# A change to a kernel

A Trainium2 kernel in raw Bass. Each change is traced through the code before it is run; then its result is given, and at the end why.

## The inputs

From the reference program:

~~~python
kernel_name = 'mk_seq_preln_d1_jaxref_r8_1b211a'
~~~

The reference program's inputs, by name, type and shape:

~~~text
L0_attn_out: float32 [8, 512, 128]
L0_attn_W_write: float32 [128, 128]
L0_attn_W_read: float32 [128, 128]
L0_attn_W_alpha: float32 [1, 128]
L0_attn_W_beta: float32 [1, 128]
L0_attn_A_log: float32 [1]
L0_attn_dt_bias: float32 [1]
L0_ffn_Wr: float32 [128, 8]
L0_ffn_br: float32 [8]
L0_ffn_W1: float32 [8, 128, 512]
L0_ffn_b1: float32 [8, 512]
L0_ffn_W2: float32 [8, 512, 128]
L0_ffn_b2: float32 [8, 128]
~~~

## The kernel

This version passes the check below. Parts that the changes do not touch are left out, as marked.

~~~python
from contextlib import ExitStack
import concourse.bass as bass
from concourse import mybir
P = 128
TILES = 4
LEVELS = 7
LN_EPS = 1e-5
TOP_P = 0.8
X_SCALE = 16.0
FAR = 1e30
RSQRT_SEED = float(0x5F3759DF)
ALU = mybir.AluOpType
ACT = mybir.ActivationFunctionType
AX_X = mybir.AxisListType.X
F32 = mybir.dt.float32
F16 = mybir.dt.float16
BF16 = mybir.dt.bfloat16
I32 = mybir.dt.int32
RMAX = bass.bass_isa.ReduceOp.max
def preln_layer(nc, x_in, W_write, W_read, W_alpha, W_beta, A_log, dt_bias, Wr, br, W1, b1, W2, b2, out):
    B, T, D = x_in.shape
    E, _, F = W1.shape
    N = T // P
    H = B // TILES
    G = N * B
    FB = F // P
# ... lines 27 to 31 left out
    with ctx:
        def sb(name, shape, dt=F32):
            return ctx.enter_context(nc.sbuf_tensor(name, shape, dt))
        def sem(name):
            return ctx.enter_context(nc.semaphore(name))
        x_all = sb("x_all", [P, N, B, D])
        rkT_all = sb("rkT_all", [P, B, 1 + T])
        w1f = sb("w1f", [P, E, F])
        w2f = sb("w2f", [P, E, FB, D])
        w1p = sb("w1p", [P, 2, E, F], F16)
# ... lines 42 to 60 left out
        after = sb("after", [P, P])
# ... lines 62 to 72 left out
        wmax = sb("wmax", [P, 8])
        wsq = sb("wsq", [P, 4])
        rk = [sb(f"rk{h}", [P, TILES, D]) for h in range(H)]
        wkx = [sb(f"wkx{h}", [P, TILES, P + 1]) for h in range(H)]
# ... lines 77 to 81 left out
        V = [sb(f"V{h}", [P, TILES, D]) for h in range(H)]
        LT = [sb(f"LT{h}", [P, TILES, P]) for h in range(H)]
        intraT = [sb(f"intraT{h}", [P, TILES, P]) for h in range(H)]
        X = [sb(f"X{h}", [P, TILES, P]) for h in range(H)]
        XT = [sb(f"XT{h}", [P, TILES, P]) for h in range(H)]
        Tn = [sb(f"Tn{h}", [P, TILES, P]) for h in range(H)]
        R = [sb(f"R{h}", [P, TILES, D]) for h in range(H)]
        vnew = [sb(f"vnew{h}", [P, TILES, D]) for h in range(H)]
        oT = [sb(f"oT{h}", [P, TILES, P]) for h in range(H)]
        S = [sb(f"S{h}", [P, TILES, D]) for h in range(H)]
        xn = rk
        xp = [sb(f"xp{h}", [P, 2, TILES, P], F16) for h in range(H)]
        w2words = w2f[:, :, :, :].rearrange("p e c d -> p (e c d)")
        squares = (w2p[:, :, :, :, :].rearrange("p a e c d -> p (a e c d)").bitcast(F32),
                   w1p[:, :, :, :].rearrange("p a e f -> p (a e f)").bitcast(F32))
        hf = [w2words[:, 512 * i:512 * (i + 1)] for i in range(2)]
        hp = [w1f[:, E // 2 * i:E // 2 * (i + 1), :].rearrange("p e f -> p (e f)").bitcast(F16).rearrange(
            "p (a c t) -> p a c t", a=2, c=FB) for i in range(2)]
        mst = sb("mst", [P, TILES, 6])
# ... lines 101 to 113 left out
        bank = [ctx.enter_context(nc.psum_tensor(f"bank{i}", [P, 512], F32)) for i in range(8)]
        tl = lambda b: bank[b][:, :].rearrange("p (t c) -> p t c", t=TILES)
        def gq(bk):
            return [bank[b][:, 0:2 * (P + 1)].rearrange("p (t c) -> p t c", t=2) for b in bk[1:3]]
        ATT = (0, 1, 2)
        ATT_FIRST = ((0, 1, 2), (4, 5, 6))
        PREP, UP, DOWN = 3, (4, 5), (6, 7)
        TURN = (3, 4)
        ZC = (3, 7)
        zc = lambda b, lo, hi: bank[ZC[b]][:, 2 * lo:2 * hi].rearrange("p (g c) -> p c g", c=2)
        sums = lambda b, k, lo, hi: bank[ZC[b]][:, 2 * G + k * (hi - lo):2 * G + (k + 1) * (hi - lo)]
        PART = ((0, B), (B, G))
        x_landed = [sem(f"x_landed{n}") for n in range(N)]
        small_landed = sem("small_landed")
        w1_landed, w2_landed = sem("w1_landed"), sem("w2_landed")
        ident_ready, tri_ready, consts = sem("ident_ready"), sem("tri_ready"), sem("consts")
        pool_link, dve_link, act_link = sem("pool_link"), sem("dve_link"), sem("act_link")
# ... lines 131 to 137 left out
        base_ready = sem("base_ready")
        scale_ready, w_squares, small_scaled = sem("scale_ready"), sem("w_squares"), sem("small_scaled")
        att = [{k: sem(f"att{h}_{k}") for k in
                ("wkx", "ldU", "wkT_ps", "wkt", "gq_ps", "B_ps", "expB", "D_ps", "dec", "rkd", "V_ps", "V", "WS_ps",
# ... lines 142 to 148 left out
        def done(n, h, per=1, k=0):
            return n * (H * per) + (h * per + k + 1)
        def nth(n, per=1, k=0):
            return n * per + (k + 1)
# ... lines 153 to 156 left out
        NSMALL = 10
        UNITS = E * FB
        DOWN_LAG, GATHER_LAG = FB + 1, 2 * FB + 1
        FIRST_ROUTER = ((7, 8), (9, 10, 11), (12, 13), (14, 15), (16, 17), (18, 19, 20, 21), (22, 23, 24, 25, 26))
        LATER = {7: (0,), 8: (1, 2), 9: (3, 4), **{s + 5: (s,) for s in range(5, 27)}}
        T_AT = [6 + 2 * k for k in range(1, LEVELS)]
        TURN_AT = [t + 2 for t in T_AT[:-1]]
        @block.sync
        def _(sp):
# ... lines 166 to 170 left out
            for n in range(1, N):
                sp.dma_start(x_all[:, n, :, :], x_v[n]).then_inc(x_landed[n], 16)
            sp.dma_start(w1f[:, :, :], W1.rearrange("e h f -> h e f")).then_inc(w1_landed, 16)
            for e in range(E):
                sp.dma_start(w2f[:, e, :, :], W2[e].rearrange("(c p) h -> p c h", p=P)).then_inc(w2_landed, 16)
            with sp.Fori(0, N) as n:
                for h in range(H):
# ... lines 178 to 182 left out
        def _(pool):
            count = [0]
            def link(ins):
                count[0] += 1
                ins.then_inc(pool_link, 1)
                pool.wait_ge(pool_link, count[0])
            link(pool.memset(ident[:, :], 0.0))
            pool.affine_select(out=ident[:, :], in_=ident[:, :], compare_op=ALU.not_equal, fill=1.0, base=0,
                               pattern=[[-1, P]], channel_multiplier=1).then_inc(ident_ready, 1)
            pool.memset(rkT_all[:, :, 0:1], 0.0).then_inc(zero_done, 1)
# ... lines 193 to 196 left out
            link(pool.memset(after[:, :], 1.0))
            pool.affine_select(out=upto[:, :], in_=upto[:, :], compare_op=ALU.is_ge, fill=0.0, base=0,
                               pattern=[[1, P]], channel_multiplier=-1)
            pool.affine_select(out=after[:, :], in_=after[:, :], compare_op=ALU.is_gt, fill=0.0, base=0,
                               pattern=[[-1, P]], channel_multiplier=1).then_inc(tri_ready, 1)
            pool.memset(ones_b[:, :], 1.0)
# ... lines 203 to 206 left out
            link(pool.memset(join[:, :, :], 0.0))
            pool.affine_select(out=ident_b[:, :], in_=ident_b[:, :], compare_op=ALU.not_equal, fill=1.0, base=0,
                               pattern=[[-1, P]], channel_multiplier=1)
            pool.affine_select(out=after_b[:, :], in_=after_b[:, :], compare_op=ALU.is_gt, fill=0.0, base=0,
                               pattern=[[-1, P]], channel_multiplier=1)
            pool.affine_select(out=far_b[:, :], in_=far_b[:, :], compare_op=ALU.is_gt, fill=-FAR, base=0,
                               pattern=[[1, P]], channel_multiplier=-1)
            pool.affine_select(out=ge_tri[:, :, :], in_=ge_tri[:, :, :], compare_op=ALU.is_ge, fill=0.0, base=0,
                               pattern=[[1, E], [-1, E]], channel_multiplier=0)
            v0 = join[:, 0, :].rearrange("p (c s) -> p c s", s=2)[:, :, 1]
            pool.affine_select(out=v0, in_=v0, compare_op=ALU.not_equal, fill=-1.0, base=0,
                               pattern=[[-2, P // 2]], channel_multiplier=1)
            for k in range(1, LEVELS):
                b = 1 << k
                v = join[:, k, :].rearrange("p (c s w) -> p c s w", s=2, w=b)[:, :, 0, :]
                link(pool.memset(v, -1.0))
                link(pool.affine_select(out=v, in_=v, compare_op=ALU.is_ge, fill=0.0, base=-b,
                                        pattern=[[-2 * b, P // (2 * b)], [0, b]], channel_multiplier=1))
                last = pool.affine_select(out=v, in_=v, compare_op=ALU.is_ge, fill=0.0, base=2 * b - 1,
                                          pattern=[[2 * b, P // (2 * b)], [0, b]], channel_multiplier=-1)
            last.then_inc(consts, 1)
            for h in range(H):
                pool.memset(S[h][:, :, :], 0.0).then_inc(zero_done, 1)
            def log_decays(n, h):
                for q in range(3):
                    ins = pool.tensor_tensor(ldU[h][:, q, :, :], upto[:, :].unsqueeze(1).to_broadcast([P, TILES, P]),
                                             bc(ldp[:, q, bass.ds(n * B + TILES * h, TILES)], P), ALU.mult)
                ins.then_inc(att[h]["ldU"], 1)
            def keys(n, h):
                a = att[h]
                pool.wait_ge(a["x1"], nth(n))
                pool.tensor_copy(wkx[h][:, :, :],
                                 rkT_all[:, TILES * h:TILES * h + TILES, bass.ds(n * P, P + 1)]).then_inc(a["wkx"], 1)
                log_decays(n, h)
            def decayed(n, h):
                pool.wait_ge(att[h]["expB"], nth(n))
                pool.tensor_tensor(rkd[h][:, :, :], wkx[h][:, :, 1:P + 1], expB[h][:, :, :],
                                   ALU.mult).then_inc(att[h]["rkd"], 1)
            def first_level(n, h):
                a = att[h]
                pool.wait_ge(a["LT"], nth(n))
                pool.tensor_tensor(Tn[h][:, :, :], LT[h][:, :, :],
                                   join[:, 0, :].unsqueeze(1).to_broadcast([P, TILES, P]), ALU.mult).then_inc(a["tmp0"], 1)
                pool.wait_ge(a["tmp0"], nth(n))
                pool.tensor_tensor(XT[h][:, :, :], Tn[h][:, :, :],
                                   ident[:, :].unsqueeze(1).to_broadcast([P, TILES, P]), ALU.add).then_inc(a["XT0"], 1)
# ... lines 253 to 259 left out
            KEYS_AFTER = E - 1
# ... lines 261 to 278 left out
        def _(act):
# ... lines 280 to 291 left out
            def keep_rkT(n, h):
                act.wait_ge(rkT_ps, done(n, h))
                src = tl(TURN[h] if n == 0 else TURN[0])
                if n == 0:
                    act.activation(wkx[h][:, :, 1:P + 1], src, ACT.Copy).then_inc(att[h]["wkx"], 1)
                first = P - 1 if n == 0 else 0
                act.activation(rkT_all[:, TILES * h:TILES * h + TILES, n * P + 1 + first:n * P + P + 1], src[:, :, first:P],
                               ACT.Copy).then_inc(rkT_sb, 1)
            def base(n, h, i):
                act.activation(xg(n, h)[:, i, :], xg(n, h)[:, i, :], ACT.Identity, scale=col(sc["one"], n, h, i),
                               bias=col(sc["nmr"], n, h, i)).then_inc(base_ready, 1)
            def gates_exp(p):
                lo, hi = PART[p]
                act.wait_ge(exp_in, 2 * p + 2)
                act.activation(s2["u"][:, :, lo:hi], s2["n"][:, :, lo:hi], ACT.Exp).then_inc(act_link, 1)
                act.activation(sc["num"][:, lo:hi], sc["mb"][:, lo:hi], ACT.Exp).then_inc(exp_out, 1)
                act.wait_ge(act_link, 2 + p)
                act.activation(sc["la"][:, lo:hi], s2["u"][:, 0, lo:hi], ACT.Ln, bias=1.0).then_inc(exp_out, 1)
            def decays_exp(p):
                lo, hi = PART[p]
                act.wait_ge(cum_ps, 3 * p + 3)
                for k, name in enumerate(("dexp", "ced", "tail")):
                    act.activation(sc[name][:, lo:hi], sums(p, k, lo, hi), ACT.Exp).then_inc(exp_out, 1)
            for h in range(H):
                keep_rkT(0, h)
            gates_exp(0)
            decays_exp(0)
            act.wait_ge(cols_ready, 1)
            def scaled(dst, bk, name, n, h):
                for i in range(TILES):
                    ins = act.activation(dst[h][:, i, :], tl(bk)[:, i, :], ACT.Copy, scale=col(sc[name], n, h, i))
                return ins
            def att_keys(n, h, bk):
                act.wait_ge(att[h]["wkT_ps"], nth(n))
                scaled(wkt, bk[0], "tail", n, h).then_inc(att[h]["wkt"], 1)
            def att_expB(n, h, bk):
                act.wait_ge(att[h]["B_ps"], nth(n))
                act.activation(expB[h][:, :, :], tl(bk[0]), ACT.Exp).then_inc(att[h]["expB"], 1)
            def att_dec(n, h, bk):
                act.wait_ge(att[h]["D_ps"], nth(n))
                act.activation(dec[h][:, :, :], tl(bk[0]), ACT.Exp).then_inc(att[h]["dec"], 1)
            def att_v(n, h, bk):
                act.wait_ge(att[h]["V_ps"], nth(n))
                scaled(V, bk[0], "nrm", n, h).then_inc(att[h]["V"], 1)
            def att_x0(n, h, bk):
                act.wait_ge(att[h]["X0_ps"], nth(n))
                act.activation(X[h][:, :, :], tl(bk[2]), ACT.Copy).then_inc(att[h]["X0"], 1)
            def att_xt(n, h, bk, k):
                act.wait_ge(att[h]["turn_ps"], nth(n, LEVELS - 2, k - 1))
                act.activation(XT[h][:, :, :], tl(bk[2]), ACT.Copy).then_inc(att[h]["XT"], 1)
            def att_vnew(n, h, bk):
                act.wait_ge(att[h]["VN_ps"], nth(n))
                scaled(vnew, bk[0], "beta", n, h).then_inc(att[h]["vnew"], 1)
            def att_oT(n, h, bk):
                act.wait_ge(att[h]["OT_ps"], nth(n))
                act.activation(oT[h][:, :, :], tl(bk[2]), ACT.Copy).then_inc(att[h]["oT"], 1)
            def weight_squares(k, w):
                half = E * F // 2
                for i in range(2):
                    act.activation(squares[k][:, i * half:(i + 1) * half], w[:, i * half:(i + 1) * half], ACT.Square,
                                   accum_out=wsq[:, 2 * k + i:2 * k + i + 1]).then_inc(w_squares, 1)
            def high_1(e):
                act.activation(w1p[:, 0, e, :], w1f[:, e, :], ACT.Copy, scale=wmax[:, 4:5]).then_inc(w1_hi, 1)
            def high_2(e):
                act.activation(w2p[:, 0, e, :, :], w2f[:, e, :, :], ACT.Copy, scale=wmax[:, 5:6]).then_inc(w2_hi, 1)
                act.activation(w2f[:, e, :, :], w2f[:, e, :, :], ACT.Copy, scale=wmax[:, 5:6]).then_inc(w2_hi, 1)
            BASE_AT = (9, 11, 13, 15)
            def att_at(u, n, h):
                bk = ATT
                if u == 0:
                    att_keys(n, h, bk)
                if u == 1:
                    att_expB(n, h, bk)
                if u == 3:
                    att_dec(n, h, bk)
                if u == 4:
                    att_v(n, h, bk)
                if u == 7:
                    att_x0(n, h, bk)
                if u in TURN_AT:
                    att_xt(n, h, bk, TURN_AT.index(u) + 1)
                if u in BASE_AT:
                    base(n, h, BASE_AT.index(u))
                if u == 20:
                    att_vnew(n, h, bk)
                if u == 21:
                    att_oT(n, h, bk)
            def prep_at(u, n, h):
                if u == 5:
                    act.wait_ge(m["xnT_ps"], done(n, h))
                    act.activation(xp[h][:, 0, :, :], tl(PREP), ACT.Copy, scale=X_SCALE).then_inc(m["xhi"], 1)
                if u == 10:
                    act.wait_ge(m["lg"], done(n, h))
                    act.activation(pe_[:, :, :], lg[:, :, :], ACT.Exp).then_inc(m["e"], 1)
                if u == 22:
                    act.wait_ge(m["gT_ps"], done(n, h))
                    act.activation(gT[h][:, :, :], bank[PREP][0:E, :].rearrange("p (t c) -> p t c", t=TILES),
                                   ACT.Copy).then_inc(m["gT"], 1)
            def slot(moe, prep, attn, before):
                n, h = moe
                for u in range(UNITS):
                    e, c = divmod(u, FB)
                    act.wait_ge(m["up_ps"], done(n, h, UNITS, u))
                    act.wait_ge(m["hlo"], done(n, h, UNITS, u))
                    act.activation(hf[u % 2], bank[UP[u % 2]][:, :], ACT.Relu, bias=b1s[:, e, c:c + 1]).then_inc(m["hf"], 1)
                    if c == 0:
                        act.wait_ge(m["dn_ps"], done(n, h, E, e))
                    act.activation(hp[e % 2][:, 0, c, :], bank[UP[u % 2]][:, :], ACT.Relu,
                                   bias=b1s[:, e, c:c + 1]).then_inc(m["hhi"], 1)
                    if attn:
                        att_at(u, *attn)
                    if before is None:
                        for stage in FIRST_ROUTER[u] if u < len(FIRST_ROUTER) else ():
                            prep_at(stage, *moe)
                    if prep:
                        for stage in (u,) if before else LATER.get(u, ()):
                            prep_at(stage, *prep)
            for stage in (att_keys, att_expB, att_dec, att_v):
                for h in range(H):
                    stage(0, h, ATT_FIRST[h])
            act.wait_ge(w1_landed, 16)
            att_x0(0, 0, ATT_FIRST[0])
            weight_squares(0, w1f[:, :, :].rearrange("p e f -> p (e f)"))
            att_x0(0, 1, ATT_FIRST[1])
            act.wait_ge(w2_landed, 16 * E)
            weight_squares(1, w2words)
            keep_rkT(1, 0)
            act.wait_ge(rk_made, H)
            for k in range(1, LEVELS - 1):
                for h in range(H):
                    att_xt(0, h, ATT_FIRST[h], k)
                if k == 1:
                    keep_rkT(1, 1)
                    keep_rkT(2, 0)
                    for i in range(TILES):
                        base(0, 0, i)
                if k == 2:
                    keep_rkT(2, 1)
                    keep_rkT(3, 0)
                    act.wait_ge(scale_ready, 3)
                    act.wait_ge(w_squares, 4)
                    high_1(0)
                    high_1(1)
                if k == 3:
                    keep_rkT(3, 1)
                    high_1(2)
                    high_2(0)
                    high_1(3)
                if k == 4:
                    gates_exp(1)
                    high_2(1)
                    high_1(4)
                    high_2(2)
                if k == 5:
                    decays_exp(1)
                    high_1(5)
            att_vnew(0, 0, ATT_FIRST[0])
            high_1(6)
            high_2(3)
            high_1(7)
            att_oT(0, 0, ATT_FIRST[0])
            high_2(4)
            for i in range(TILES):
                base(0, 1, i)
            att_vnew(0, 1, ATT_FIRST[1])
            high_2(5)
            att_oT(0, 1, ATT_FIRST[1])
            high_2(6)
            prep_at(5, 0, 0)
            high_2(7)
            act.nop().then_inc(m["hhi"], 2)
            act.wait_ge(w1_lo, E)
            act.wait_ge(w2_lo, 2)
            act.wait_ge(cols_ready, 2)
            slot((0, 0), (0, 1), (1, 0), None)
            with act.Fori(0, N - 2) as n:
                slot((n, 1), (n + 1, 0), (n + 1, 1), (n, 0))
                slot((n + 1, 0), (n + 1, 1), (n + 2, 0), (n, 1))
            slot((N - 2, 1), (N - 1, 0), (N - 1, 1), (N - 2, 0))
            slot((N - 1, 0), (N - 1, 1), None, (N - 2, 1))
            slot((N - 1, 1), None, None, (N - 1, 0))
        @block.vector
        def _(dve):
            count = [0]
            def link(ins):
                count[0] += 1
                ins.then_inc(dve_link, 1)
                dve.wait_ge(dve_link, count[0])
            def rsqrt(x, y, q, link):
                link(dve.tensor_scalar(y.bitcast(I32), x.bitcast(I32), -0.5, RSQRT_SEED, ALU.mult, ALU.add))
                for _ in range(3):
                    link(dve.scalar_tensor_tensor(q, y, -0.5, y, ALU.mult, ALU.mult))
                    link(dve.tensor_tensor(q, q, x, ALU.mult))
                    link(dve.scalar_tensor_tensor(y, q, 1.5, y, ALU.add, ALU.mult))
            def statistics(n):
                dve.wait_ge(x_landed[n], 16)
                for b in range(B):
                    dve.bn_stats(stats[:, n * B + b, :], x_all[:, n, b, :]).then_inc(stats_done, 1)
            def moments(p):
                dve.wait_ge(stats_done, PART[p][1])
                for g in range(*PART[p]):
                    last = dve.bn_aggr(mv[:, g, :], stats[:, g, :])
                link(last)
            def norms(p):
                lo, hi = PART[p]
                mean, var = mv[:, lo:hi, 0], mv[:, lo:hi, 1]
                dve.tensor_scalar(s2["v"][:, 0, lo:hi], var, LN_EPS, None, ALU.add)
                link(dve.tensor_scalar(s2["v"][:, 1, lo:hi], var, float(D), 1e-30, ALU.mult, ALU.max))
                rsqrt(s2["v"][:, :, lo:hi], s2["r"][:, :, lo:hi], s2["q"][:, :, lo:hi], link)
                rstd, rn = s2["r"][:, 0, lo:hi], s2["r"][:, 1, lo:hi]
                link(dve.scalar_tensor_tensor(sc["f"][:, lo:hi], rstd, 1e12, rn, ALU.mult, ALU.min))
                dve.tensor_scalar(sc["one"][:, lo:hi], rstd, 1.0, None, ALU.add)
                dve.scalar_tensor_tensor(sc["nmr"][:, lo:hi], mean, -1.0, rstd, ALU.mult, ALU.mult)
            def read_keys(n, h):
                if n > 0:
                    dve.wait_ge(rkT_ps, done(n - 1, h))
                for i in range(TILES):
                    g = n * B + TILES * h + i
                    ins = dve.tensor_scalar(rk[h][:, i, :], x_all[:, n, TILES * h + i, :], mv[:, g, 0:1],
                                            sc["f"][:, g:g + 1], ALU.subtract, ALU.mult)
                ins.then_inc(rk_made, 1)
            def lengths(p):
                lo, hi = PART[p]
                s = sc["nrm"][:, lo:hi]
                link(dve.tensor_tensor(s, s2["v"][:, 1, lo:hi], s2["r"][:, 1, lo:hi], ALU.mult))
                link(dve.tensor_tensor(s, s, s2["r"][:, 0, lo:hi], ALU.mult))
                link(dve.tensor_scalar(s, s, 1e-12, None, ALU.max))
            def gates_in(p):
                lo, hi = PART[p]
                z, na = s2["z"][:, :, lo:hi], s2["n"][:, :, lo:hi]
                dve.wait_ge(z_ps, PART[p][1] // TILES)
                link(dve.tensor_tensor(z, zc(p, lo, hi), sc["nrm"][:, lo:hi].unsqueeze(1).to_broadcast([P, 2, hi - lo]), ALU.mult))
                dve.wait_ge(small_landed, 16 * NSMALL)
                link(dve.tensor_scalar(s2["z"][:, 0, lo:hi], s2["z"][:, 0, lo:hi], dtb[:, :], None, ALU.add))
                dve.scalar_tensor_tensor(na, z, -1.0, z, ALU.mult, ALU.min).then_inc(exp_in, 1)
                dve.tensor_scalar(sc["mb"][:, lo:hi], s2["z"][:, 1, lo:hi], 0.0, None, ALU.min).then_inc(exp_in, 1)
# ... lines 528 to 545 left out
            def decays_out(p):
                lo, hi = PART[p]
                dve.wait_ge(exp_out, 5 * p + 5)
                dve.tensor_scalar(sc["ndexp"][:, lo:hi], sc["dexp"][:, lo:hi], -1.0, None, ALU.mult).then_inc(cols_ready, 1)
            def weight_bounds():
                dve.wait_ge(w_squares, 4)
                dve.tensor_reduce(wmax[:, 0:2], wsq[:, :].rearrange("p (w i) -> p w i", w=2), AX_X, ALU.max)
                dve.wait_ge(b1T_sb, 1)
                for k, t in ((2, wrf[:, :]), (3, b1s[:, :, :].rearrange("p e c -> p (e c)"))):
                    last = dve.tensor_reduce(wmax[:, k:k + 1], t, AX_X, ALU.max, apply_absolute_value=True)
                last.then_inc(scale_ready, 1)
            def weight_scales():
                dve.wait_ge(scale_ready, 2)
                link(dve.tensor_scalar(wmax[:, 4:8], wmax[:, 4:8], 1e-30, None, ALU.max))
                link(dve.tensor_scalar(wmax[:, 4:6].bitcast(I32), wmax[:, 4:6].bitcast(I32), 0.5, float(0x3F800000 // 2),
                                       ALU.mult, ALU.add))
                link(dve.scalar_tensor_tensor(wmax[:, 4:5], wmax[:, 4:5], float(P), wmax[:, 7:8], ALU.mult, ALU.add))
                link(dve.tensor_scalar(wmax[:, 4:7].bitcast(I32), wmax[:, 4:7].bitcast(I32), 0x7F800000, None, ALU.bitwise_and))
                link(dve.reciprocal(wmax[:, 4:7], wmax[:, 4:7]))
                link(dve.tensor_scalar(wmax[:, 4:5], wmax[:, 4:5], 2.0 ** 14 / X_SCALE, None, ALU.mult))
                link(dve.tensor_scalar(wmax[:, 5:7], wmax[:, 5:7], 2.0 ** 12, None, ALU.mult))
                dve.nop().then_inc(scale_ready, 1)
            def weight_small():
                b1c = b1s[:, :, :].rearrange("p e c -> p (e c)")
                dve.tensor_scalar(wmax[:, 0:1], wmax[:, 6:7], X_SCALE, None, ALU.mult)
                link(dve.scalar_tensor_tensor(wmax[:, 1:2], wmax[:, 4:5], X_SCALE, wmax[:, 5:6], ALU.mult, ALU.mult))
                link(dve.reciprocal(wmax[:, 0:2], wmax[:, 0:2]))
                dve.tensor_scalar(b1c, b1c, wmax[:, 4:5], X_SCALE, ALU.mult, ALU.mult).then_inc(small_scaled, 1)
                link(dve.tensor_scalar(wrp[:, 0, :], wrf[:, :], wmax[:, 6:7], None, ALU.mult))
                dve.scalar_tensor_tensor(wrp[:, 1, :], wrf[:, :], wmax[:, 6:7], wrp[:, 0, :], ALU.mult,
                                         ALU.subtract).then_inc(small_scaled, 1)
            def att_products(n, h, bk):
                a = att[h]
                dve.wait_ge(a["gq_ps"], nth(n))
                dve.wait_ge(a["dec"], nth(n))
                for i in range(TILES):
                    ins = dve.scalar_tensor_tensor(LT[h][:, i, :], gq(bk)[i // 2][:, i % 2, 0:P], col(sc["beta"], n, h, i),
                                                   dec[h][:, i, :], ALU.mult, ALU.mult)
                ins.then_inc(a["LT"], 1)
                for c in range(2):
                    ins = dve.tensor_tensor(intraT[h][:, 2 * c:2 * c + 2, :], gq(bk)[c][:, :, 1:P + 1],
                                            dec[h][:, 2 * c:2 * c + 2, :], ALU.mult)
                ins.then_inc(a["intra"], 1)
            def att_r(n, h, bk):
                a = att[h]
                dve.wait_ge(a["WS_ps"], nth(n))
                dve.wait_ge(a["V"], nth(n))
                for i in range(TILES):
                    ins = dve.scalar_tensor_tensor(R[h][:, i, :], tl(bk[1])[:, i, :], col(sc["ndexp"], n, h, i),
                                                   V[h][:, i, :], ALU.mult, ALU.add)
                ins.then_inc(a["R"], 1)
            def att_tn(n, h, bk, k):
                a = att[h]
                dve.wait_ge(a["T_ps"], nth(n, LEVELS - 1, k - 1))
                dve.tensor_tensor(Tn[h][:, :, :], tl(bk[0]), join[:, k, :].unsqueeze(1).to_broadcast([P, TILES, P]),
                                  ALU.mult).then_inc(a["Tn"], 1)
            def att_x(n, h, bk, k):
                a = att[h]
                if k < LEVELS - 1:
                    dve.wait_ge(a["XC_ps"], nth(n, LEVELS - 2, k - 1))
                    dve.tensor_tensor(X[h][:, :, :], tl(bk[1]), X[h][:, :, :], ALU.add).then_inc(a["X"], 1)
                else:
                    dve.wait_ge(a["last_ps"], nth(n))
                    dve.tensor_tensor(XT[h][:, :, :], tl(bk[1]), XT[h][:, :, :], ALU.add).then_inc(a["A"], 1)
            def att_s(n, h, bk):
                a = att[h]
                dve.wait_ge(a["SN_ps"], nth(n))
                dve.wait_ge(a["OT_ps"], nth(n))
                for i in range(TILES):
                    ins = dve.scalar_tensor_tensor(S[h][:, i, :], S[h][:, i, :], col(sc["ced"], n, h, i),
                                                   tl(bk[1])[:, i, :], ALU.mult, ALU.add)
                ins.then_inc(a["S"], 1)
            def att_x1(n, h, bk):
                dve.wait_ge(att[h]["O_ps"], nth(n))
                dve.wait_ge(base_ready, done(n, h, TILES, TILES - 1))
                dve.tensor_tensor(xg(n, h), tl(bk[0]), xg(n, h), ALU.add).then_inc(att[h]["x1"], 1)
            def split_low(e):
                dve.wait_ge(w1_hi, e + 1)
                dve.scalar_tensor_tensor(w1p[:, 1, e, :], w1f[:, e, :], wmax[:, 4:5], w1p[:, 0, e, :], ALU.mult,
                                         ALU.subtract).then_inc(w1_lo, 1)
            def att_at(u, n, h):
# ... lines 627 to 639 left out
            LINKS = 40
# ... lines 641 to 648 left out
                def mlink(ins):
                    cnt[0] += 1
                    ins.then_inc(m["link"], 1)
                def prior():
                    dve.wait_ge(m["link"], n * (H * LINKS) + (h * LINKS + cnt[0]))
# ... lines 654 to 746 left out
            def gather(group, e, i):
                n, h = group
                if i == 0:
                    dve.wait_ge(m["dn_ps"], 2 + done(n, h, E, e))
                    if e == 0:
                        dve.wait_ge(m["acc0"], done(n, h))
                    else:
                        dve.wait_ge(m["acc"], 2 + done(n, h, E, e - 1))
                ins = dve.scalar_tensor_tensor(xg(n, h)[:, i, :], tl(DOWN[e % 2])[:, i, :], gates[h][:, i, e:e + 1],
                                               xg(n, h)[:, i, :], ALU.mult, ALU.add)
                if i == TILES - 1:
                    ins.then_inc(m["acc"], 1)
            def slot(moe, prep, attn, before):
                n, h = moe
                for u in range(UNITS):
                    e, c = divmod(u, FB)
                    if u >= GATHER_LAG:
                        gather(moe, *divmod(u - GATHER_LAG, TILES))
                    elif before:
                        gather(before, *divmod(UNITS + u - GATHER_LAG, TILES))
                    if attn:
                        att_at(u, *attn)
                    dve.wait_ge(m["hf"], done(n, h, UNITS, u))
                    dve.wait_ge(m["hhi"], 2 + done(n, h, UNITS, u))
                    dve.tensor_tensor(hp[e % 2][:, 1, c, :], hf[u % 2], hp[e % 2][:, 0, c, :],
                                      ALU.subtract).then_inc(m["hlo"], 1)
                    if before is None:
                        for stage in FIRST_ROUTER[u] if u < len(FIRST_ROUTER) else ():
                            prep_at(stage, *moe)
                    if prep:
                        for stage in (u,) if before else LATER.get(u, ()):
                            prep_at(stage, *prep)
            for h in range(H):
                dve.nop().then_inc(att[h]["x1"], 1)
            statistics(0)
            moments(0)
            norms(0)
            for h in range(H):
                read_keys(0, h)
            lengths(0)
            statistics(1)
            gates_in(0)
            statistics(2)
            gates_out(0)
            dve.wait_ge(tri_ready, 1)
            for q in range(3):
                ins = dve.tensor_tensor(ldU[0][:, q, :, :], upto[:, :].unsqueeze(1).to_broadcast([P, TILES, P]),
                                        bc(ldp[:, q, 0:TILES], P), ALU.mult)
            ins.then_inc(att[0]["ldU"], 1)
            decays_out(0)
            statistics(3)
            moments(1)
            norms(1)
            dve.wait_ge(zero_done, 1 + H + H)
            for h in range(H):
                dve.nop().then_inc(att[h]["S"], 1)
            def between(k, part):
                if k <= 3:
                    read_keys(k, part)
                if (k, part) == (1, 1):
                    weight_bounds()
                if (k, part) == (2, 0):
                    weight_scales()
                if (k, part) == (2, 1):
                    weight_small()
                if (k, part) == (4, 0):
                    lengths(1)
                if (k, part) == (4, 1):
                    gates_in(1)
                if (k, part) == (5, 1):
                    gates_out(1)
                if k >= 4:
                    split_low(2 * (k - 4) + part)
            att_products(0, 0, ATT_FIRST[0])
            dve.wait_ge(att[0]["LT"], 1)
            dve.wait_ge(consts, 1)
            dve.tensor_tensor(Tn[0][:, :, :], LT[0][:, :, :], join[:, 0, :].unsqueeze(1).to_broadcast([P, TILES, P]),
                              ALU.mult).then_inc(att[0]["tmp0"], 1)
            dve.wait_ge(att[0]["tmp0"], 1)
            dve.tensor_tensor(XT[0][:, :, :], Tn[0][:, :, :], ident[:, :].unsqueeze(1).to_broadcast([P, TILES, P]),
                              ALU.add).then_inc(att[0]["XT0"], 1)
            att_products(0, 1, ATT_FIRST[1])
            for h in range(H):
                att_r(0, h, ATT_FIRST[h])
            for k in range(1, LEVELS):
                for h in range(H):
                    att_tn(0, h, ATT_FIRST[h], k)
                between(k, 0)
                for h in range(H):
                    att_x(0, h, ATT_FIRST[h], k)
                between(k, 1)
            att_s(0, 0, ATT_FIRST[0])
            decays_out(1)
            att_x1(0, 0, ATT_FIRST[0])
            split_low(6)
            for u in range(4):
                prep_at(u, 0, 0)
            att_s(0, 1, ATT_FIRST[1])
            prep_at(4, 0, 0)
            att_x1(0, 1, ATT_FIRST[1])
            split_low(7)
            prep_at(6, 0, 0)
            dve.nop().then_inc(m["hlo"], 2)
            dve.nop().then_inc(m["acc"], 2)
            slot((0, 0), (0, 1), (1, 0), None)
            with dve.Fori(0, N - 2) as n:
                slot((n, 1), (n + 1, 0), (n + 1, 1), (n, 0))
                slot((n + 1, 0), (n + 1, 1), (n + 2, 0), (n, 1))
            slot((N - 2, 1), (N - 1, 0), (N - 1, 1), (N - 2, 0))
            slot((N - 1, 0), (N - 1, 1), None, (N - 2, 1))
            slot((N - 1, 1), None, None, (N - 1, 0))
            for q in range(UNITS - GATHER_LAG, UNITS):
                gather((N - 1, 1), *divmod(q, TILES))
        @block.tensor
        def _(pe):
            def turn_rk(n, h):
                pe.wait_ge(rk_made, done(n, h))
                if n > 0:
                    pe.wait_ge(rkT_sb, n * H + h)
                for i in range(TILES):
                    ins = pe.transpose(tl(TURN[h] if n == 0 else TURN[0])[:, i, :], rk[h][:, i, :], ident[:, :])
                ins.then_inc(rkT_ps, 1)
            def alpha_beta(n, h):
                pe.wait_ge(rkT_sb, done(n, h))
                for i in range(TILES):
                    g = n * B + TILES * h + i
                    keys = rkT_all[:, TILES * h + i, n * P + 1:n * P + P + 1] if n else wkx[h][:, i, 1:P + 1]
                    ins = pe.matmul(bank[ZC[min(n, 1)]][:, 2 * g:2 * g + 2], keys, wab[:, :], start=True, stop=True)
                ins.then_inc(z_ps, 1)
            def decay_sums(p):
                lo, hi = PART[p]
                pe.wait_ge(ld_ready, 3 * p + 1)
                for k, t in enumerate((upto, ones, after)):
                    pe.matmul(sums(p, k, lo, hi), t[:, :], sc["ld"][:, lo:hi], start=True, stop=True).then_inc(cum_ps, 1)
# ... lines 881 to 890 left out
            pe.wait_ge(zero_done, 1 + H)
            def att_keys(n, h, bk):
                a = att[h]
                pe.wait_ge(a["x1"], nth(n))
                pe.wait_ge(a["wkx"], nth(n))
                for i in range(TILES):
                    ins = pe.transpose(tl(bk[0])[:, i, :], wkx[h][:, i, 0:P], ident[:, :])
                ins.then_inc(a["wkT_ps"], 1)
            def att_b(n, h, bk):
                a = att[h]
                pe.wait_ge(a["ldU"], nth(n))
                pe.wait_ge(a["wkt"], nth(n))
                for q in range(3):
                    ins = pe.matmul(bank[bk[0]][:, :], ones_b[:, :], ldU[h][:, q, :, :].rearrange("p t c -> p (t c)"),
                                    start=(q == 0), stop=(q == 2))
                ins.then_inc(a["B_ps"], 1)
            def att_gq(n, h, bk):
                for i in range(TILES):
                    ins = pe.matmul(gq(bk)[i // 2][:, i % 2, :], wkx[h][:, i, 0:P], wkx[h][:, i, :], start=True, stop=True)
                ins.then_inc(att[h]["gq_ps"], 1)
            def att_d(n, h, bk):
                a = att[h]
                pe.wait_ge(a["expB"], nth(n))
                for q in range(3):
                    pe.matmul(bank[bk[0]][:, :], after_b[:, :], ldU[h][:, q, :, :].rearrange("p t c -> p (t c)"),
                              start=(q == 0), stop=False)
                pe.matmul(bank[bk[0]][:, :], ident_b[:, :], far_b[:, :].unsqueeze(1).to_broadcast([P, TILES, P]),
                          start=False, stop=True).then_inc(a["D_ps"], 1)
            def att_v(n, h, bk):
                a = att[h]
                pe.wait_ge(a["dec"], nth(n))
                for i in range(TILES):
                    ins = pe.matmul(tl(bk[0])[:, i, :], wkx[h][:, i, 1:P + 1], WwT[:, :], start=True, stop=True)
                ins.then_inc(a["V_ps"], 1)
            def att_ws(n, h, bk):
                a = att[h]
                pe.wait_ge(a["intra"], nth(n))
                pe.wait_ge(a["S"], nth(n))
                for i in range(TILES):
                    ins = pe.matmul(tl(bk[1])[:, i, :], wkx[h][:, i, 0:P], S[h][:, i, :], start=True, stop=True)
                ins.then_inc(a["WS_ps"], 1)
            def att_x0(n, h, bk):
                a = att[h]
                pe.wait_ge(a["XT0"], nth(n))
                for i in range(TILES):
                    ins = pe.transpose(tl(bk[2])[:, i, :], XT[h][:, i, :], ident[:, :])
                ins.then_inc(a["X0_ps"], 1)
            def att_t(n, h, bk, k):
                a = att[h]
                if k == 1:
                    pe.wait_ge(a["X0"], nth(n))
                    pe.wait_ge(a["V"], nth(n))
                else:
                    pe.wait_ge(a["X"], nth(n, LEVELS - 2, k - 2))
                for i in range(TILES):
                    ins = pe.matmul(tl(bk[0])[:, i, :], LT[h][:, i, :], X[h][:, i, :], start=True, stop=True)
                ins.then_inc(a["T_ps"], 1)
            def att_turn(n, h, bk, k):
                for i in range(TILES):
                    ins = pe.transpose(tl(bk[2])[:, i, :], X[h][:, i, :], ident[:, :])
                ins.then_inc(att[h]["turn_ps"], 1)
            def att_xc(n, h, bk, k):
                a = att[h]
                pe.wait_ge(a["Tn"], nth(n, LEVELS - 1, k - 1))
                if k == 1:
                    pe.wait_ge(a["R"], nth(n))
                else:
                    pe.wait_ge(a["XT"], nth(n, LEVELS - 2, k - 2))
                for i in range(TILES):
                    if k < LEVELS - 1:
                        ins = pe.matmul(tl(bk[1])[:, i, :], XT[h][:, i, :], Tn[h][:, i, :], start=True, stop=True)
                    else:
                        ins = pe.matmul(tl(bk[1])[:, i, :], Tn[h][:, i, :], XT[h][:, i, :], start=True, stop=True)
                ins.then_inc(a["XC_ps"] if k < LEVELS - 1 else a["last_ps"], 1)
            def att_vn(n, h, bk):
                a = att[h]
                pe.wait_ge(a["A"], nth(n))
                for i in range(TILES):
                    ins = pe.matmul(tl(bk[0])[:, i, :], XT[h][:, i, :], R[h][:, i, :], start=True, stop=True)
                ins.then_inc(a["VN_ps"], 1)
            def att_so(n, h, bk):
                a = att[h]
                pe.wait_ge(a["vnew"], nth(n))
                pe.wait_ge(a["rkd"], nth(n))
                for i in range(TILES):
                    ins = pe.matmul(tl(bk[1])[:, i, :], wkt[h][:, i, :], vnew[h][:, i, :], start=True, stop=True)
                ins.then_inc(a["SN_ps"], 1)
                for i in range(TILES):
                    pe.matmul(tl(bk[2])[:, i, :], S[h][:, i, :], rkd[h][:, i, :], start=True, stop=False)
                    ins = pe.matmul(tl(bk[2])[:, i, :], vnew[h][:, i, :], intraT[h][:, i, :], start=False, stop=True)
                ins.then_inc(a["OT_ps"], 1)
            def att_o(n, h, bk):
                a = att[h]
                pe.wait_ge(a["oT"], nth(n))
                for i in range(TILES):
                    ins = pe.matmul(tl(bk[0])[:, i, :], oT[h][:, i, :], WoT[:, :], start=True, stop=True)
                ins.then_inc(a["O_ps"], 1)
            def att_at(u, n, h):
                bk = ATT
                for at, stage in ((0, att_keys), (1, att_b), (2, att_gq), (3, att_d), (4, att_v), (5, att_ws), (7, att_x0),
                                  (20, att_vn), (21, att_so), (23, att_o)):
                    if u == at:
                        stage(n, h, bk)
                if u in T_AT:
                    att_t(n, h, bk, T_AT.index(u) + 1)
                if u in TURN_AT:
                    att_turn(n, h, bk, TURN_AT.index(u) + 1)
                if u - 1 in T_AT:
                    att_xc(n, h, bk, T_AT.index(u - 1) + 1)
            def prep_at(u, n, h):
                if u == 5:
                    pe.wait_ge(m["xn"], done(n, h))
                    for i in range(TILES):
                        ins = pe.transpose(tl(PREP)[:, i, :], xn[h][:, i, :], ident[:, :])
                    ins.then_inc(m["xnT_ps"], 1)
                if u == 7:
                    pe.wait_ge(m["xlo"], done(n, h))
                    for i in range(TILES):
                        for a in range(2):
                            ins = pe.matmul(bank[PREP][:, 2 * E * i:2 * E * i + 2 * E], xp[h][:, a, i, :],
                                            wrp[:, :, :].rearrange("p w e -> p (w e)"), start=(a == 0), stop=(a == 1))
                    ins.then_inc(m["lg_ps"], 1)
                if u == 22:
                    pe.wait_ge(m["gate"], done(n, h))
                    for i in range(TILES):
                        ins = pe.transpose(bank[PREP][0:E, i * P:(i + 1) * P], gate[h][:, i, :], ident[:, :])
                    ins.then_inc(m["gT_ps"], 1)
                if u == 24:
                    pe.wait_ge(m["gT"], done(n, h))
                    for i in range(TILES):
                        ins = pe.matmul(tl(PREP)[:, i, :], gT[h][:, i, :], b2_sb[:, :], start=True, stop=True)
                    ins.then_inc(m["b2_ps"], 1)
            def down(group, e, i):
                n, h = group
                if i == 0:
                    pe.wait_ge(m["hlo"], 2 + done(n, h, UNITS, e * FB + FB - 1))
                    pe.wait_ge(m["acc"], done(n, h, E, e))
                for c in range(FB):
                    for j, (a, w) in enumerate(((0, 0), (0, 1), (1, 0))):
                        ins = pe.matmul(tl(DOWN[e % 2])[:, i, :], hp[e % 2][:, a, c, i * P:(i + 1) * P],
                                        w2p[:, w, e, c, :], start=(c == 0 and j == 0),
                                        stop=(c == FB - 1 and j == 2))
                if i == TILES - 1:
                    ins.then_inc(m["dn_ps"], 1)
            def slot(moe, prep, attn, before):
                n, h = moe
                def up(u):
                    e, c = divmod(u, FB)
                    pe.wait_ge(m["hhi"], done(n, h, UNITS, u))
                    for j, (a, w) in enumerate(((0, 0), (1, 0), (0, 1))):
                        ins = pe.matmul(bank[UP[u % 2]][:, :], w1p[:, w, e, c * P:(c + 1) * P],
                                        xp[h][:, a, :, :].rearrange("p t c -> p (t c)"), start=(j == 0), stop=(j == 2))
                    ins.then_inc(m["up_ps"], 1)
                for u in range(UNITS):
# ... lines 1045 to 1054 left out
                    if before is None:
                        for stage in FIRST_ROUTER[u] if u < len(FIRST_ROUTER) else ():
                            prep_at(stage, *moe)
                    if prep:
                        for stage in (u,) if before else LATER.get(u, ()):
                            prep_at(stage, *prep)
            for stage in (att_keys, att_gq):
                for h in range(H):
                    stage(0, h, ATT_FIRST[h])
            decay_sums(0)
            pe.wait_ge(consts, 1)
            pe.wait_ge(cols_ready, 1)
            for stage in (att_b, att_d, att_v, att_ws, att_x0):
                for h in range(H):
                    stage(0, h, ATT_FIRST[h])
            def between(k, part):
                if (k, part) == (1, 1):
                    turn_rk(1, 0)
                if (k, part) == (2, 0):
                    alpha_beta(1, 0)
                    turn_rk(1, 1)
                if (k, part) == (2, 1):
                    alpha_beta(1, 1)
                    turn_rk(2, 0)
                if (k, part) == (3, 0):
                    alpha_beta(2, 0)
                    turn_rk(2, 1)
                if (k, part) == (3, 1):
                    alpha_beta(2, 1)
                    turn_rk(3, 0)
                if (k, part) == (4, 0):
                    alpha_beta(3, 0)
                    turn_rk(3, 1)
                if (k, part) == (4, 1):
                    alpha_beta(3, 1)
                if (k, part) == (6, 0):
                    decay_sums(1)
            for k in range(1, LEVELS):
                for h in range(H):
                    att_t(0, h, ATT_FIRST[h], k)
                    if k > 1:
                        att_turn(0, h, ATT_FIRST[h], k - 1)
                between(k, 0)
                for h in range(H):
                    att_xc(0, h, ATT_FIRST[h], k)
                between(k, 1)
            for h in range(H):
                for stage in (att_vn, att_so, att_o):
                    stage(0, h, ATT_FIRST[h])
            pe.wait_ge(small_scaled, 2)
            prep_at(5, 0, 0)
# ... lines 1106 to 1120 left out
_INS = ['L0_attn_out', 'L0_attn_W_write', 'L0_attn_W_read', 'L0_attn_W_alpha', 'L0_attn_W_beta', 'L0_attn_A_log',
        'L0_attn_dt_bias', 'L0_ffn_Wr', 'L0_ffn_br', 'L0_ffn_W1', 'L0_ffn_b1', 'L0_ffn_W2', 'L0_ffn_b2']
def kernel(**inputs):
# ... lines 1124 to 1129 left out
    for name in _INS:
        a = _np.ascontiguousarray(inputs[name])
        arrays[f"in_{name}_dram"] = a
        args.append(nc.dram_tensor(f"in_{name}_dram", a.shape, _mybir.dt.from_np(a.dtype), kind="ExternalInput").ap())
    x = inputs['L0_attn_out']
    args.append(nc.dram_tensor("out_0_dram", x.shape, _mybir.dt.float32, kind="ExternalOutput").ap())
# ... lines 1136 to 1139 left out
~~~

## The check

Each version is built for the chip and then run in the instruction-level simulator with its race detector on. The run must end, and the outputs must be finite and agree with the reference within bounds. A version can fail by a data race, a semaphore race, a deadlock, NaN or inf, wrong values, a read of memory that it has not written, or a refusal by the build. The simulator fills memory that was never written with NaN and refuses most reads of bytes that still belong to an earlier tile.

## Change 1, to the kernel above

~~~diff
--- before.py
+++ after.py
@@ -345,11 +345,12 @@
             def att_oT(n, h, bk):
                 act.wait_ge(att[h]["OT_ps"], nth(n))
                 act.activation(oT[h][:, :, :], tl(bk[2]), ACT.Copy).then_inc(att[h]["oT"], 1)
-            def weight_squares(k, w):
-                half = E * F // 2
-                for i in range(2):
-                    act.activation(squares[k][:, i * half:(i + 1) * half], w[:, i * half:(i + 1) * half], ACT.Square,
-                                   accum_out=wsq[:, 2 * k + i:2 * k + i + 1]).then_inc(w_squares, 1)
+            def weight_squares(k, i):
+                half = slice(i * E * F // 2, (i + 1) * E * F // 2)
+                w = w2words if k else w1f[:, :, :].rearrange("p e f -> p (e f)")
+                act.wait_ge(w2_landed if k else w1_landed, 16 * (E if k else 1))
+                act.activation(squares[k][:, half], w[:, half], ACT.Square,
+                               accum_out=wsq[:, 2 * k + i:2 * k + i + 1]).then_inc(w_squares, 1)
             def high_1(e):
                 act.activation(w1p[:, 0, e, :], w1f[:, e, :], ACT.Copy, scale=wmax[:, 4:5]).then_inc(w1_hi, 1)
             def high_2(e):
@@ -406,15 +407,18 @@
                     if prep:
                         for stage in (u,) if before else LATER.get(u, ()):
                             prep_at(stage, *prep)
-            for stage in (att_keys, att_expB, att_dec, att_v):
+            for stage in (att_keys, att_expB):
                 for h in range(H):
                     stage(0, h, ATT_FIRST[h])
-            act.wait_ge(w1_landed, 16)
+            att_dec(0, 0, ATT_FIRST[0])
+            weight_squares(0, 0)
+            att_dec(0, 1, ATT_FIRST[1])
+            att_v(0, 0, ATT_FIRST[0])
             att_x0(0, 0, ATT_FIRST[0])
-            weight_squares(0, w1f[:, :, :].rearrange("p e f -> p (e f)"))
+            att_v(0, 1, ATT_FIRST[1])
             att_x0(0, 1, ATT_FIRST[1])
-            act.wait_ge(w2_landed, 16 * E)
-            weight_squares(1, w2words)
+            weight_squares(0, 1)
+            weight_squares(1, 0)
             keep_rkT(1, 0)
             act.wait_ge(rk_made, H)
             for k in range(1, LEVELS - 1):
@@ -423,8 +427,7 @@
                 if k == 1:
                     keep_rkT(1, 1)
                     keep_rkT(2, 0)
-                    for i in range(TILES):
-                        base(0, 0, i)
+                    weight_squares(1, 1)
                 if k == 2:
                     keep_rkT(2, 1)
                     keep_rkT(3, 0)
@@ -450,6 +453,8 @@
             high_2(3)
             high_1(7)
             att_oT(0, 0, ATT_FIRST[0])
+            for i in range(TILES):
+                base(0, 0, i)
             high_2(4)
             for i in range(TILES):
                 base(0, 1, i)
@@ -796,18 +801,17 @@
             decays_out(0)
             statistics(3)
             moments(1)
-            norms(1)
             dve.wait_ge(zero_done, 1 + H + H)
             for h in range(H):
                 dve.nop().then_inc(att[h]["S"], 1)
             def between(k, part):
                 if k <= 3:
                     read_keys(k, part)
-                if (k, part) == (1, 1):
+                if (k, part) == (2, 0):
                     weight_bounds()
-                if (k, part) == (2, 0):
+                if (k, part) == (2, 1):
                     weight_scales()
-                if (k, part) == (2, 1):
+                if (k, part) == (3, 0):
                     weight_small()
                 if (k, part) == (4, 0):
                     lengths(1)
@@ -826,6 +830,7 @@
             dve.tensor_tensor(XT[0][:, :, :], Tn[0][:, :, :], ident[:, :].unsqueeze(1).to_broadcast([P, TILES, P]),
                               ALU.add).then_inc(att[0]["XT0"], 1)
             att_products(0, 1, ATT_FIRST[1])
+            norms(1)
             for h in range(H):
                 att_r(0, h, ATT_FIRST[h])
             for k in range(1, LEVELS):
~~~

### Trace

1. Hunks, in order.
- `weight_squares(k, i)` now does one half per call, picks `w` itself, and waits `w1_landed` 16 or `w2_landed` 16*E. It touches `squares[k]` (over w2p/w1p), `wsq`, `w_squares`.
- ACT's opening: `att_dec`, `att_v`, `att_x0` and three squares are interleaved.
- ACT, k == 1: `base(0, 0, i)` is removed and `weight_squares(1, 1)` added after `keep_rkT(2, 0)`.
- ACT after `att_oT(0, 0)`: `base(0, 0, i)` appears.
- DVE: `norms(1)` moves from after `moments(1)` to after `att_products(0, 1)`.
- DVE `between`: `weight_bounds` goes from (1,1) to (2,0), `weight_scales` from (2,0) to (2,1), `weight_small` from (2,1) to (3,0).

2. Halves and operands. `slice(i * E * F // 2, (i + 1) * E * F // 2)` gives [0, EF/2) and [EF/2, EF), as before. `w2words` is p (e c d), EF columns because `hf` and `squares` already use that extent. Accumulator columns are 0, 1, 2, 3 over the four calls (0,0), (0,1), (1,0), (1,1). Each call exists exactly once, so `w_squares` ends at 4. Operands are SBUF fp32 on ACT, legal as before. Every call reads its weight after the full landing count: one DMA for w1, all E DMAs for w2, so no partial count is used.

3. Are the scratch bytes free? `squares[0]` is w2p, `squares[1]` is w1p. Their next printed writers are `high_2(0)` at k == 3 and `high_1(0)` at k == 2, both behind `act.wait_ge(w_squares, 4)`. `high_2` also rewrites w2f in place, again after that wait, so the late (1,1) read of w2f is safe. Uses of w1f/w2f as `hp`/`hf` start in the slots, later still.

4. Could ACT's new opening stall against PE? ACT order: keys h0,h1; expB h0,h1; dec h0; square; dec h1; v h0; x0 h0; v h1; x0 h1.
PE order after att_b: att_d h0,h1; att_v h0,h1; att_ws h0,h1; att_x0 h0,h1. PE's att_v h1 needs `dec` h1, which ACT issues before its x0 h0. Square (0,0) waits only on a DMA that SP issues without a printed condition.
ACT x0 h0 waits `X0_ps`, which lies behind PE att_ws h1, which needs `intra` h1. DVE `att_products(0, 1)` needs `gq_ps` and `dec` h1: both available. DVE's preceding Tn/XT0 for h0 needs LT and consts only. So X0_ps h0 arrives without V h1. The cycle suspected between `att_x0(0, 0)` and `att_v(0, 1)` does not exist.

5. PSUM in that stretch. ACT reads bank 0 or 4 for V, and 2 or 6 for X0. PE next writes bk[0] in `att_t` k=1, which waits both X0 and V. PE writes bk[2] in att_turn after att_t k=2, later than the X0 wait. PE att_x0 writes bk[2] after `intra` for that h, waited in att_ws. Reordering v and x0 on ACT leaves each bank's handover intact.

6. `norms(1)` after `att_products(0, 1)`: who uses its results? `sc["f"]` and mv columns B..G are first read by `read_keys(1, 0)` in between(1,0), after `att_r` and `att_tn`; `f` is written through `link`. `lengths(1)` reads s2 at (4,0). `one`/`nmr` for n = 0 come from `norms(0)`. ACT's reads for n = 1 follow `cols_ready` 2, incremented by `decays_out(1)` much later on DVE.
Did att_products rely on norms(1)'s links, for instance for `beta` from gates_out (left out)? `moments(1)` still ends in `link(last)`, a wait on a DVE instruction issued after gates_out(0) and decays_out(0). That wait remains ahead of the products. `norms(1)` itself reads mv that moments linked. Column ranges B..G are disjoint from part 0.

7. The hardest question: DVE now blocks at (2,0) on `w_squares` 4, whose fourth increment comes after ACT's `keep_rkT(2, 0)`. Is there a cycle?
- ACT at k = 1: att_xt(1) h0,h1 need turn_ps 1, from PE's k=2 loop, after att_t(2), which needs X >= 1 from DVE att_x(1). That is issued before DVE k=2.
- keep_rkT(1,1) needs rkT_ps 4: PE turn_rk(1,1) at (2,0), needing rk_made 4 (DVE (1,1)) and rkT_sb 3 (keep_rkT(1,0), earlier on ACT).
- keep_rkT(2,0) needs rkT_ps 5: PE turn_rk(2,0) at (2,1). Before it PE runs att_xc(2), needing Tn 2 (DVE att_tn(2), before between(2,0)) and XT 1 (ACT, done). alpha_beta(1,1) needs rkT_sb 4 (keep_rkT(1,1)).
- turn_rk(2,0) needs rk_made 5: `read_keys(2, 0)`, first in DVE's between(2,0), ahead of weight_bounds. It waits rkT_ps 3, from turn_rk(1,0) at (1,1).
So (1,1) squares run and DVE is released. No X >= 2 is needed on that path.

8. Next waits. weight_scales at (2,1) wants `scale_ready` 2; weight_bounds gives the first, and the second lies in left-out lines (Pool's are likely), not to be guessed at. `read_keys(2, 1)` precedes it, giving rk_made 6.
ACT k == 2 runs att_xt(2) (turn_ps 2 after X >= 2, DVE att_x(2), which follows weight_bounds), keep_rkT(2,1) (PE (3,0)) and keep_rkT(3,0) (PE (3,1), rk_made 7). read_keys(3,0) is first at (3,0), before weight_small. PE att_xc(3) wants XT 2, already issued by ACT, and Tn 3, after (2,1). Only then does ACT wait `scale_ready` 3. DVE's weight_scales does not need ACT beyond w_squares. It closes.

9. weight_small at (3,0): it reads wmax 4:7, finished by weight_scales through links, and overwrites wmax 0:2 after the `scale_ready` 2 wait. b1s is scaled before ACT's slots; PE's `small_scaled` 2 wait stands after its k loop. split_low(0) at (4,0) wants w1_hi 1, from ACT k == 2; split_low(2) at (5,0) wants 3, from ACT k == 3 behind keep_rkT(3,1), whose rk_made 8 comes at (3,1). PE turn_rk(3,1) is at (4,0). All reachable.

10. `base(0, 0, i)` moved: it overwrites x_all for (0, 0) in place. Prior readers are statistics(0) and read_keys(0, 0); ACT's `act.wait_ge(rk_made, H)` still precedes. Its consumer `att_x1(0, 0)` waits `base_ready` done(0,0,4,3) = 4; the four (0,0) increments still come before the four (0,1) ones, and the (0,1) consumer waits 8. ACT reaches base after att_oT(0,0), which needs OT_ps from PE att_so(0,0). That needs vnew (ACT, earlier) and rkd (Pool). DVE waits in att_x1 while PE goes to att_vn(0,1), which needs A h1, already issued by DVE. No loop.

11. Weighing. The riskiest new access is the late `weight_squares(1, 1)` with DVE's wait at (2,0); it is closed by `read_keys(k, part)` standing ahead of `weight_bounds()`, and the overwrite by `act.wait_ge(w_squares, 4)`. The remaining uncertainty is Pool's unseen order around `scale_ready`. The forecast is that the version passes.

Verdict before the run: it passes the check (chance of passing: 90 in 100).

### Result

The version passed the check.

## Why change 1 passed

A near version deadlocked:

~~~text
DeadlockException: Deadlock detected!
simulate(): machine quiescent with 35 timeline(s) still parked — deadlock:
  core 0 I-188: parked on SemWait { wait: SyncWait { sync_type: semaphore, id: 129, ant_name: Some("scale_ready"), wait_mode: sem_ge_imm, wait_value: Some(1), wait_reg: None }, receive_overhead_ns: 35 }
  core 0 I-2089: parked on SemWait { wait: SyncWait { sync_type: semaphore, id: 130, ant_name: Some("w_squares"), wait_mode: sem_ge_imm, wait_value: Some(4), wait_reg: None }, receive_overhead_ns: 7 }
[cut]
~~~

From that version to this one:

~~~diff
--- before.py
+++ after.py
@@ -802,5 +802,4 @@
             statistics(3)
             moments(1)
-            norms(1)
             dve.wait_ge(zero_done, 1 + H + H)
             for h in range(H):
@@ -809,5 +808,5 @@
                 if k <= 3:
                     read_keys(k, part)
-                if (k, part) == (1, 1):
+                if (k, part) == (2, 0):
                     weight_bounds()
                 if (k, part) == (2, 1):
@@ -832,4 +831,5 @@
                               ALU.add).then_inc(att[0]["XT0"], 1)
             att_products(0, 1, ATT_FIRST[1])
+            norms(1)
             for h in range(H):
                 att_r(0, h, ATT_FIRST[h])
~~~

The tightest place is DVE's wait `dve.wait_ge(w_squares, 4)` in `weight_bounds`. The change puts the fourth increment, `weight_squares(1, 1)`, after `keep_rkT(2, 0)` on ACT. That `keep_rkT` waits `rkT_ps` 5, from PE's `turn_rk(2, 0)` at (2, 1), which waits `rk_made` 5 and stands behind `att_xc` k = 2, which needs `Tn` 2. DVE supplies both: `att_tn` for k = 2 comes before `between(2, 0)`, and `read_keys(2, 0)` comes first inside it. With `if (k, part) == (2, 0):` before `weight_bounds()`, both are issued ahead of the wait.

The near version had `if (k, part) == (1, 1):`. There DVE would stop before `Tn` 2 and `read_keys(2, 0)`, so PE, then ACT, then `w_squares` stall in a ring. The message agrees: I-2089 is parked on `w_squares` at `wait_value: Some(4)`, likely DVE's wait. I-188, on `scale_ready` 1, is likely a follower, since `weight_bounds` raises that semaphore first; its line is left out. The rule comes from the code: each engine runs its waits in program order, so a wait must not precede work its own increment depends on. Moving `norms(1)` does not enter this ring.

On a chip. No chip run of this version is shown, and a pass in the simulator leaves that open.

The trace in hindsight. The forecast was right, by the real cause: step 7 followed `w_squares` 4 back to `read_keys(2, 0)` and `Tn` 2, and its counts hold (`rkT_ps` 4 and 5, `rk_made` 4 and 5, `rkT_sb` 3 and 4).
Step 4 is false in "needs LT and consts only": XT0 also waits `att[0]["tmp0"]` 1, raised by DVE's own Tn instruction just before, so no cycle follows.
Step 6 is false in "mv columns B..G are first read by `read_keys(1, 0)`": `norms(1)` reads them first, as that step later says itself.
Step 2 gives a false reason in "because `hf` and `squares` already use that extent": `hf` takes only columns 0 to 1023 of `w2words`, while EF is UNITS * 128 and the stages run past u = 20; the old `weight_squares(1, w2words)`, which indexed up to EF, is what supports the extent.
Step 8 left the second `scale_ready` increment open, on left-out lines; the pass settles that it arrives in the simulator.

To carry over. When work that raises a semaphore is moved later on one engine, trace that engine's preceding waits back to the waiting engine, and check that everything they need from it is issued before its own wait.
